# A change to a kernel

A Trainium2 kernel in raw Bass. Each change is traced through the code before it is run; then its result is given, and at the end why.

## The inputs

From the reference program:

~~~python
kernel_name = 'mk_vit_tower_d1_tok_img1024_r4_1e751f'
~~~

The reference program's inputs, by name, type and shape:

~~~text
x: float32 [2, 1, 1024, 256]
L0_tok_W1: float32 [256, 128]
L0_tok_b1: float32 [128]
L0_tok_W2: float32 [128, 1]
L0_tok_b2: float32 [1]
L0_attn_W_kv: float32 [256, 64]
L0_attn_g_kv: float32 [64]
L0_attn_W_kdec: float32 [64, 256]
L0_attn_W_vdec: float32 [64, 256]
L0_attn_W_q: float32 [256, 128]
L0_attn_W_qdec: float32 [128, 256]
L0_attn_W_krope: float32 [256, 512]
L0_attn_W_qrope: float32 [128, 512]
L0_attn_W_o: float32 [256, 256]
L0_ffn_gate_weight: float32 [8, 256]
L0_ffn_gate_up_proj: float32 [8, 512, 256]
L0_ffn_down_proj: float32 [8, 256, 256]
L0_ffn_similarity_matrix: float32 [8, 8]
~~~

## The kernel

This version passes the check below. Parts that the changes do not touch are left out, as marked.

~~~python
from contextlib import ExitStack
import concourse.bass as bass
from concourse import mybir
F32 = mybir.dt.float32
F32R = mybir.dt.float32r
BF16 = mybir.dt.bfloat16
ALU = mybir.AluOpType
ACT = mybir.ActivationFunctionType
AX = mybir.AxisListType
P = 128
B, T, D = 2, 1024, 256
TT = B * T // P
BT = T // P
DC = D // P
HEADS, CON, ROPE = 16, 16, 32
HD = CON + ROPE
J = 4
G = HEADS // J
KVR, QR = 64, 128
E, F = 8, 256
FC = F // P
TOKH = 128
W = 512
FULL = 256
NW = B * T // W
BIG = float(2 ** 100)
LOWEST = -3.0e38
class Chain:
    def __init__(self, eng, sem, base=0):
        self.eng, self.sem, self.base, self.n = eng, sem, base, 0
    def did(self, ins):
        self.n += 1
        ins.then_inc(self.sem, 1)
        return ins
    def settle(self):
        self.eng.wait_ge(self.sem, self.base + self.n)
def head_start(eng, *sems):
    for s in sems:
        eng.sem_inc(s, 1)
def three(pe, out, stat, mov, first=True, last=True):
    (sh, sl), (mh, ml) = stat, mov
    pe.matmul(out, sh, mh, start=first, stop=False)
    pe.matmul(out, sh, ml, start=False, stop=False)
    return pe.matmul(out, sl, mh, start=False, stop=last)
def prepare(nc, d, k):
    with ExitStack() as ctx:
        def sb(name, shape, dt=F32):
            return ctx.enter_context(nc.sbuf_tensor(name, shape, dt))
        def sem(name):
            return ctx.enter_context(nc.semaphore(name))
# ... lines 51 to 59 left out
        ex = sb("ex", [P, TT])
        rs = sb("rs", [P, TT])
        wt = sb("wt", [P, TT])
        stats = sb("stats", [P, TT, 6])
        mv = sb("mv", [P, TT, 2])
        ve = sb("ve", [P, TT])
        sd = sb("sd", [P, TT])
        rstd = sb("rstd", [P, TT])
        xn = xin
# ... lines 69 to 82 left out
        ps = [ctx.enter_context(nc.psum_tensor(f"pa{i}", [P, W], F32)) for i in range(8)]
# ... lines 84 to 87 left out
        diff_ready, exp_ready, var_ready, sd_ready = (sem(n) for n in ("diff_ready", "exp_ready", "var_ready", "sd_ready"))
        xn_ready, turned, xn_turned = (sem(n) for n in ("xn_ready", "turned", "xn_turned"))
# ... lines 90 to 93 left out
        dve_step, pool_step, mask_in = sem("dve_step"), sem("pool_step"), sem("mask_in")
        with nc.Block() as block:
            @block.sync
            def _(sp):
                for c in range(DC):
                    sp.dma_start(xT[:, c, :], d["xT"][c * P:(c + 1) * P, :]).then_inc(xT_in, 16)
                sp.dma_start(w1[:], d["W1"].rearrange("(c p) h -> p c h", p=P)).then_inc(tok_w_in, 16)
                sp.dma_start(b1[:], d["b1"].rearrange("(p a) -> p a", a=1)).then_inc(tok_w_in, 16)
                sp.dma_start(w2[:], d["W2"]).then_inc(tok_w_in, 16)
                sp.dma_start(b2[:], d["b2"].rearrange("(p a) -> p a", a=1).to_broadcast([P, 1])).then_inc(tok_w_in, 16)
                sp.dma_start(xin[:], d["x"].rearrange("(t p) e -> p t e", p=P)).then_inc(x_in, 16)
                sp.dma_start(wq[:], d["W_q"].rearrange("(c p) r -> p c r", p=P)).then_inc(low_w_in, 16)
                sp.dma_start(wkv[:], d["W_kv"].rearrange("(c p) r -> p c r", p=P)).then_inc(low_w_in, 16)
                sp.dma_start(gkv[:], d["g_kv"].rearrange("(a r) -> a r", a=1).to_broadcast([P, KVR])).then_inc(low_w_in, 16)
                sp.dma_start(wkr[:], d["W_krope"].rearrange("(c p) n -> p c n", p=P)).then_inc(dec_w_in, 16)
                sp.dma_start(wqx[:, :, 0:J * ROPE], d["W_qrope"].rearrange("p (g n) -> p g n", g=G)).then_inc(dec_w_in, 16)
                sp.dma_start(wqx[:, :, J * ROPE:J * HD], d["W_qdec"].rearrange("p (g n) -> p g n", g=G)).then_inc(dec_w_in, 16)
                for r in range(2):
                    rows = slice(r * KVR, (r + 1) * KVR)
                    sp.dma_start(wkx[rows, :, 0:J * CON], d["W_kdec"].rearrange("p (g n) -> p g n", g=G)).then_inc(dec_w_in, 16)
                    sp.dma_start(wkx[rows, :, J * CON:], d["W_vdec"].rearrange("p (g n) -> p g n", g=G)).then_inc(dec_w_in, 16)
                sp.dma_start(k["cos"][:], d["cos"].rearrange("(t p) r -> p t r", p=P)).then_inc(tab_in, 16)
                sp.dma_start(k["sin"][:], d["sin"].rearrange("(t p) r -> p t r", p=P)).then_inc(tab_in, 16)
                sp.wait_ge(tab_in, 32)
# ... lines 118 to 277 left out
def kvtmp(k, n):
    return k["kv"][:, n * W:(n + 1) * W]
def chunks():
    for t in range(BT):
        for ck in range(t // 4 + 1):
            yield t, ck, min(W, (t + 1) * P - ck * W)
def steps():
    for c in range(BT // 4):
        for kt in range(4 * c + 4):
            yield c, kt, max(0, kt - 4 * c) * P
CH = list(chunks())
ST = list(steps())
NC, NS = len(CH), len(ST)
RAWS = 4
TILES = ((0, 3), (3, 6), (6, 8), (8, 8))
VALUES = ((0, 3), (3, 5), (5, 9), (9, 12))
NV = len(VALUES)
def slot(tiles):
    first, after = tiles
# ... lines 297 to 313 left out
def attention(nc, k):
    with ExitStack() as ctx:
        def sb(name, shape, dt=F32):
            return ctx.enter_context(nc.sbuf_tensor(name, shape, dt))
        def sem(name):
            return ctx.enter_context(nc.semaphore(name))
        Q0, K0 = 2 * J * ROPE, 2 * J * ROPE + J * CON
        V0 = 2 * J * ROPE + 2 * J * CON
        SCALE = float(1.0 / (float(HD) ** 0.5))
# ... lines 323 to 329 left out
        mx = sb("mx", [P, 2, BT])
# ... lines 331 to 334 left out
        xn, qc, kv, vst, att = (k[n] for n in ("xn", "qc", "kv", "vst", "att"))
        ident, ident_b, mask_qk, mask_kq = (k[n] for n in ("ident", "ident_b", "mask_qk", "mask_kq"))
        prep = [ctx.enter_context(nc.psum_tensor(f"prep{i}", [P, W], F32)) for i in range(2)]
        mxp = [ctx.enter_context(nc.psum_tensor(f"mxp{i}", [P, W], F32)) for i in range(2)]
        sc = [ctx.enter_context(nc.psum_tensor(f"sc{i}", [P, W], F32)) for i in range(2)]
        acc = ctx.enter_context(nc.psum_tensor("acc", [P, W], F32))
        otr = ctx.enter_context(nc.psum_tensor("otr", [P, W], F32))
# ... lines 342 to 347 left out
        def next_half(g, b):
            return (g, 1) if b == 0 else (g + 1, 0)
# ... lines 350 to 376 left out
        with nc.Block() as block:
# ... lines 378 to 393 left out
                def turn(hd, j, b, hh, projected):
                    pe.wait_ge(raw_ready, projected)
                    pe.wait_ge(kst_ready, 1 + hd * 2 + hh)
                    for i in range(4):
                        last = pe.transpose(prep[0][0:2 * HD, i * P:(i + 1) * P],
                                            khl[:, b, 4 * hh + i, j].rearrange("p a r -> p (a r)").bitcast(F32), ident[:])
                    last.then_inc(k_turned, 1)
                    pe.wait_ge(qb_ready, 1 + hd * 2 + hh)
                    for i in range(4):
                        last = pe.transpose(prep[1][0:2 * HD, i * P:(i + 1) * P],
                                            qd[:, b, 4 * hh + i, j].rearrange("p a r -> p (a r)"), ident[:])
                    last.then_inc(q_turned, 1)
# ... lines 406 to 504 left out
            def _(act):
# ... lines 506 to 520 left out
                def operands(hd, r, hh):
# ... lines 522 to 526 left out
                    act.wait_ge(q_turned, 1 + hd * 2 + (hh + 1))
                    act.activation(qa[0:2 * HD, r, cols], prep[1][0:2 * HD, :], ACT.Copy).then_inc(qa_ready, 1)
                def max_rows(hd, r):
                    act.wait_ge(m_turned, hd * 2 + 1)
                    act.activation(qa[2 * HD:2 * HD + 2, r, 0:W], mxp[0][0:2, :], ACT.Copy).then_inc(mrow_ready, 1)
                def exponential(hd, u):
                    lo = ST[u][2]
# ... lines 534 to 536 left out
                    elif u >= 2:
                        act.wait_ge(av_done, 1 + hd * NV)
                    act.activation(prob[:, u, lo:W], sc[u % 2][:, lo:W], ACT.Exp, scale=SCALE).then_inc(exp_done, 1)
                def group(g, last):
                    for hd, half, j, b, events in slots(g, last):
# ... lines 542 to 564 left out
            def _(pool):
                with pool.Fori(0, G - 1) as g:
                    arrange(pool, pool_step, g * 2, g * 2 + 1, 1)
                    arrange(pool, pool_step, g * 2 + 1, g * 2 + 2, 0)
                arrange(pool, pool_step, 2 * G - 2, 2 * G - 1, 1)
            @block.vector
            def _(dve):
                def low_queries(hd, r, hh):
                    cols = slice(hh * W, (hh + 1) * W)
                    dve.wait_ge(qa_ready, hd * 2 + (hh + 1))
                    dve.tensor_tensor(qb[0:2 * HD, r, cols], prep[1][0:2 * HD, :],
                                      qa[0:2 * HD, r, cols].bitcast(F32), ALU.subtract).then_inc(qb_ready, 1)
                def maximum(hd, x):
                    t, ck, w = CH[x]
                    dve.wait_ge(max_ps, hd * NC + (x + 1))
                    dve.tensor_reduce(k["pmax"][:, ck, t:t + 1], mxp[x % 2][:, 0:w], AX.X, ALU.max).then_inc(max_taken, 1)
                def maxima(hd, r):
                    dve.wait_ge(max_taken, 1 + hd * NC + NC)
                    dve.tensor_tensor(mx[:, r], k["pmax"][:, 0, :], k["pmax"][:, 1, :], ALU.max).then_inc(dve_step, 1)
                    dve.wait_ge(dve_step, hd * 2 + 1)
                    dve.tensor_scalar(mcol[:, r, :, 0], mx[:, r], -1.0, None, ALU.mult).then_inc(dve_step, 1)
                    dve.wait_ge(dve_step, hd * 2 + 2)
                    dve.scalar_tensor_tensor(out=mcol[:, r, :, 1], in0=mx[:, r], scalar=-1.0,
                                             in1=mcol[:, r, :, 0].bitcast(F32), op0=ALU.mult, op1=ALU.subtract).then_inc(mcol_ready, 1)
                def max_rows(hd, r):
                    dve.wait_ge(m_turned, hd * 2 + 2)
                    dve.tensor_copy(qa[2 * HD:2 * HD + 2, r, W:2 * W], mxp[1][0:2, :]).then_inc(mrow2_ready, 1)
                def take_output(hd):
                    dve.wait_ge(av_done, 1 + hd * NV + NV)
                    dve.wait_ge(o_turned, 1 + hd)
                    dve.tensor_copy(osb[:], acc[:, 0:2 * P]).then_inc(o_taken, 1)
                def divide(hd, g, j, b):
                    dve.wait_ge(o_turned, 1 + hd + 1)
                    o = otr[:, 0:BT * 32].rearrange("p (t r) -> p t r", t=BT)
                    dve.wait_ge(att_ready, 1 + hd)
                    dve.reciprocal(rcp[:], o[:, :, CON]).then_inc(o_step, 1)
                    dve.wait_ge(o_step, hd + 1)
                    dst = att[:, b * BT:(b + 1) * BT, bass.ds((g * J + j) * CON, CON)]
                    dve.tensor_tensor(dst, o[:, :, 0:CON],
                                      rcp[:].rearrange("p (t a) -> p t a", a=1).to_broadcast([P, BT, CON]),
                                      ALU.mult).then_inc(att_ready, 1)
                def group(g, last):
                    for hd, half, j, b, events in slots(g, last):
# ... lines 608 to 630 left out
def experts(nc, d, k):
    with ExitStack() as ctx:
        def sb(name, shape, dt=F32):
            return ctx.enter_context(nc.sbuf_tensor(name, shape, dt))
        def sem(name):
            return ctx.enter_context(nc.semaphore(name))
        att, h, ident = k["att"], k["h"], k["ident"]
        wo = sb("wo", [P, DC, D])
        attT = sb("attT", [P, DC, B * T])
        stats = sb("stats2", [P, TT, 6])
        mv = sb("mv2", [P, TT, 2])
        ve = sb("ve2", [P, TT])
        sd = sb("sd2", [P, TT])
        rstd = sb("rstd2", [P, TT])
        xn = att
        yT = attT
        yh = sb("yh", [P, DC, B * T], F32R)
        yl = sb("yl", [P, DC, B * T], F32R)
        gw = sb("gw", [P, DC, E])
        gu = sb("gu", [P, 2, DC, 2 * F])
        dn = sb("dn", [P, 2, FC, D])
        guh = sb("guh", [P, 2, DC, 2 * F], F32R)
        gul = sb("gul", [P, 2, DC, 2 * F], F32R)
        dnh = sb("dnh", [P, 2, FC, D], F32R)
        dnl = sb("dnl", [P, 2, FC, D], F32R)
        sg = sb("sg", [P, 2, FC, W])
        hm = sb("hm", [P, 2, FC, W])
        hmh = sb("hmh", [P, 2, FC, W], F32R)
        hml = sb("hml", [P, 2, FC, W], F32R)
        R = {n: sb("r_" + n, [P, TT, E]) for n in ("lg", "ex", "p", "eq", "cd", "f1", "f2", "p2", "wd", "cb")}
        S = {n: sb("s_" + n, [P, TT]) for n in ("mx", "sum", "r", "m1", "m2", "c", "w1", "w2", "t")}
        rank = sb("rank", [P, E])
        M = {n: sb("m_" + n, [P, E, E]) for n in ("sim", "ms", "eq", "cd", "map", "id", "t")}
        V = {n: sb("v_" + n, [P, E]) for n in ("pres", "prim", "neg", "bs", "c", "go", "stay")}
        prod = sb("prod", [P, TT, E, E])
        ones = sb("ones", [P, P])
        iot = sb("iot", [P, E])
        ps = [ctx.enter_context(nc.psum_tensor(f"pc{i}", [P, W], F32)) for i in range(8)]
        (wo_in, gw_in, at_turned, at_ready, o_ps, h_ready, var_ready, sd_ready, xn_ready, y_turned, y_full, y_hi, y_lo,
         lg_ps, lg_max, ex_ready, pres_ready, pres_ps, cb_ready, w_split, gu_ps, sg_ready, hm_ready,
         hmh_ready, hml_ready, w_hi, dn_ps, acc_done, dve_step, pool_step, out_done, const2) = (sem(n) for n in (
             "wo_in", "gw_in", "at_turned", "at_ready", "o_ps", "h_ready", "var2_ready", "sd2_ready", "xn2_ready",
             "y_turned", "y_full", "y_hi", "y_lo", "lg_ps", "lg_max", "ex2_ready", "pres_ready", "pres_ps", "cb_ready",
             "w_split", "gu_ps", "sg_ready", "hm_ready", "hmh_ready", "hml_ready", "w_hi", "dn_ps",
             "acc_done", "dve2_step", "pool2_step", "out_done", "const2"))
        ex_in = [sem(f"ex_in{u}") for u in range(2)]
        with nc.Block() as block:
            @block.sync
            def _(sp):
                sp.dma_start(wo[:], d["W_o"].rearrange("(c p) n -> p c n", p=P)).then_inc(wo_in, 16)
                sp.dma_start(gw[:], d["gateT"].rearrange("(c p) e -> p c e", p=P)).then_inc(gw_in, 16)
                sp.dma_start(M["sim"][:].rearrange("p a b -> p (a b)"),
                             d["sim"].rearrange("a b -> (a b)").rearrange("(o n) -> o n", o=1).to_broadcast([P, E * E])).then_inc(gw_in, 16)
                with sp.Fori(0, E // 2) as e2:
                    for u in range(2):
                        e = e2 * 2 + u
                        sp.wait_ge(w_split, 1 + e2 * 2)
                        sp.dma_start(gu[:, u], d["guT"][bass.ds(e, 1)].rearrange("o (c p) f -> p (o c) f", p=P)).then_inc(ex_in[u], 16)
                        sp.dma_start(dn[:, u], d["dnT"][bass.ds(e, 1)].rearrange("o (c p) f -> p (o c) f", p=P)).then_inc(ex_in[u], 16)
                sp.wait_ge(acc_done, 1 + E * NW)
                sp.dma_start(d["out"].rearrange("(t p) e -> p t e", p=P), h[:]).then_inc(out_done, 16)
                sp.wait_ge(out_done, 16)
            @block.gpsimd
            def _(pool):
                pool.iota(iot[:], pattern=[[-1, E]], base=E, channel_multiplier=0,
                          allow_small_or_imprecise_dtypes=True).then_inc(pool_step, 1)
                pool.memset(M["id"][:], 0.0).then_inc(pool_step, 1)
                pool.wait_ge(pool_step, 2)
                pool.affine_select(out=M["id"][:], in_=M["id"][:], compare_op=ALU.not_equal, fill=1.0,
                                   base=0, pattern=[[1, E], [-1, E]], channel_multiplier=0).then_inc(const2, 1)
                pool.memset(ones[:], 1.0).then_inc(const2, 1)
                head_start(pool, w_split)
                with pool.Fori(0, E // 2) as e2:
                    for u in range(2):
                        e = e2 * 2 + u
                        pool.wait_ge(w_hi, e + 1)
                        pool.tensor_tensor(gul[:, u], gu[:, u], guh[:, u].bitcast(F32), ALU.subtract)
                        pool.tensor_tensor(dnl[:, u], dn[:, u], dnh[:, u].bitcast(F32), ALU.subtract).then_inc(w_split, 1)
            @block.tensor
            def _(pe):
                for n in range(NW):
                    for c in range(DC):
                        m = n * DC + c
                        if m >= 4:
                            pe.wait_ge(at_ready, m - 3)
                        for i in range(4):
                            last = pe.transpose(ps[m % 4][:, i * P:(i + 1) * P], att[:, 4 * n + i, c * P:(c + 1) * P], ident[:])
                        last.then_inc(at_turned, 1)
                pe.wait_ge(wo_in, 16)
                for t in range(TT):
                    pe.wait_ge(at_ready, (t // 4) * DC + 2)
                    if t >= 4:
                        pe.wait_ge(h_ready, t - 3)
                    for c in range(DC):
                        last = pe.matmul(ps[4 + t % 4][:, 0:D], attT[:, c, t * P:(t + 1) * P], wo[:, c, :], start=(c == 0), stop=(c == DC - 1))
                    last.then_inc(o_ps, 1)
                for n in range(NW):
                    pe.wait_ge(xn_ready, 4 * n + 4)
                    for c in range(DC):
                        m = n * DC + c
                        if m >= 4:
                            pe.wait_ge(y_lo, m - 3)
                        for i in range(4):
                            last = pe.transpose(ps[m % 4][:, i * P:(i + 1) * P], xn[:, 4 * n + i, c * P:(c + 1) * P], ident[:])
                        last.then_inc(y_turned, 1)
                pe.wait_ge(gw_in, 32)
                pe.wait_ge(y_full, NW * DC)
                for t in range(TT):
                    for c in range(DC):
                        last = pe.matmul(ps[4][:, t * E:(t + 1) * E], yT[:, c, t * P:(t + 1) * P], gw[:, c, :], start=(c == 0), stop=(c == DC - 1))
                last.then_inc(lg_ps, 1)
                pe.wait_ge(pres_ready, 1)
                pe.wait_ge(const2, 2)
                pe.matmul(ps[5][:, 0:E], ones[:], V["pres"][:], start=True, stop=True).then_inc(pres_ps, 1)
                pe.wait_ge(cb_ready, 1)
                pe.wait_ge(y_lo, NW * DC)
                def up(e, u, n):
                    it = e * NW + n
                    cols = slice(n * W, (n + 1) * W)
                    if n == 0:
                        pe.wait_ge(w_split, 1 + e + 1)
                    pe.wait_ge(hm_ready, 1 + it * FC)
                    for fc in range(FC):
                        for s in range(2):
                            f = slice(s * F + fc * P, s * F + (fc + 1) * P)
                            for c in range(DC):
                                last = three(pe, ps[2 * fc + s][:], (guh[:, u, c, f], gul[:, u, c, f]),
                                             (yh[:, c, cols], yl[:, c, cols]), c == 0, c == DC - 1)
                        last.then_inc(gu_ps, 1)
                def down(e, u, n):
                    it = e * NW + n
                    r = n % 2
                    pe.wait_ge(hml_ready, it * FC + FC)
                    pe.wait_ge(acc_done, 1 + it)
                    for i in range(4):
                        tok = slice(i * P, (i + 1) * P)
                        for fc in range(FC):
                            last = three(pe, ps[4 + i][:, 0:D], (hmh[:, r, fc, tok], hml[:, r, fc, tok]),
                                         (dnh[:, u, fc, :], dnl[:, u, fc, :]), fc == 0, fc == FC - 1)
                        last.then_inc(dn_ps, 1)
                def pair(e2, first):
                    for u in range(2):
                        for n in range(NW):
                            e = e2 * 2 + u
                            up(e, u, n)
                            if n:
                                down(e, u, n - 1)
                            elif not (first and u == 0):
                                down(e - 1, 1 - u, NW - 1)
                pair(0, True)
                with pe.Fori(1, E // 2) as e2:
                    pair(e2, False)
                down(E - 1, 1, NW - 1)
            @block.scalar
            def _(act):
                def high_weights(e2, u, first):
                    act.wait_ge(ex_in[u], e2 * 32 + 32)
                    if not first:
                        act.wait_ge(dn_ps, e2 * (8 * NW) + (u - 1) * (4 * NW))
                        act.wait_ge(w_split, 1 + e2 * 2 + (u - 1))
                    act.activation(guh[:, u], gu[:, u], ACT.Copy)
                    act.activation(dnh[:, u], dn[:, u], ACT.Copy).then_inc(w_hi, 1)
                for n in range(NW):
                    for c in range(DC):
                        m = n * DC + c
                        act.wait_ge(at_turned, m + 1)
                        act.activation(attT[:, c, n * W:(n + 1) * W], ps[m % 4][:], ACT.Copy).then_inc(at_ready, 1)
                act.wait_ge(var_ready, 1)
                act.activation(sd[:], ve[:], ACT.Sqrt).then_inc(sd_ready, 1)
                act.wait_ge(o_ps, TT)
                for n in range(NW):
                    for c in range(DC):
                        m = n * DC + c
                        cols = slice(n * W, (n + 1) * W)
                        act.wait_ge(y_turned, m + 1)
                        act.activation(yT[:, c, cols], ps[m % 4][:], ACT.Copy).then_inc(y_full, 1)
                        act.activation(yh[:, c, cols], ps[m % 4][:], ACT.Copy).then_inc(y_hi, 1)
                act.wait_ge(lg_max, 1)
                act.activation(R["ex"][:], R["lg"][:], ACT.Exp).then_inc(ex_ready, 1)
                def pair(e2, first, more):
                    for u in range(2):
                        for n in range(NW):
                            it = e2 * (2 * NW) + (u * NW + n)
                            r = n % 2
                            for fc in range(FC):
                                act.wait_ge(gu_ps, it * FC + (fc + 1))
                                act.activation(sg[:, r, fc, :], ps[2 * fc][:], ACT.Silu).then_inc(sg_ready, 1)
                            for fc in range(FC):
                                act.wait_ge(hm_ready, 1 + it * FC + (fc + 1))
                                act.activation(hmh[:, r, fc, :], hm[:, r, fc, :], ACT.Copy).then_inc(hmh_ready, 1)
                            if n == 2 and u == 0:
                                high_weights(e2, 1, first)
                            if n == 2 and u == 1 and more:
                                high_weights(e2 + 1, 0, False)
                high_weights(0, 0, True)
                pair(0, True, True)
                with act.Fori(1, E // 2 - 1) as e2:
                    pair(e2, False, True)
                pair(E // 2 - 1, False, False)
            @block.vector
            def _(dve):
                step = Chain(dve, dve_step)
                def did(ins):
                    step.did(ins)
                    step.settle()
                for t in range(TT):
                    dve.wait_ge(o_ps, t + 1)
                    dve.tensor_tensor(h[:, t, :], h[:, t, :], ps[4 + t % 4][:, 0:D], ALU.add).then_inc(h_ready, 1)
                dve.wait_ge(h_ready, TT)
                for t in range(TT):
                    step.did(dve.bn_stats(stats[:, t, :], h[:, t, :]))
                step.settle()
                for t in range(TT):
                    step.did(dve.bn_aggr(mv[:, t, :], stats[:, t, :]))
                step.settle()
                dve.tensor_scalar(ve[:], mv[:, :, 1], 1e-5, None, ALU.add).then_inc(var_ready, 1)
                dve.wait_ge(sd_ready, 1)
                did(dve.reciprocal(rstd[:], sd[:]))
                dve.wait_ge(at_turned, NW * DC)
                for t in range(TT):
                    dve.tensor_scalar(xn[:, t, :], h[:, t, :], mv[:, t, 0:1], rstd[:, t:t + 1],
                                      ALU.subtract, ALU.mult).then_inc(xn_ready, 1)
                for n in range(NW):
                    for c in range(DC):
                        m = n * DC + c
                        cols = slice(n * W, (n + 1) * W)
                        dve.wait_ge(y_hi, m + 1)
                        dve.tensor_tensor(yl[:, c, cols], ps[m % 4][:], yh[:, c, cols].bitcast(F32), ALU.subtract).then_inc(y_lo, 1)
                def wide(s):
                    return S[s][:].rearrange("p (t a) -> p t a", a=1).to_broadcast([P, TT, E])
                def each(v):
                    return v[:].rearrange("p (a e) -> p a e", a=1).to_broadcast([P, TT, E])
                dve.wait_ge(lg_ps, 1)
                lg = ps[4][:, 0:TT * E].rearrange("p (t e) -> p t e", e=E)
                did(dve.tensor_reduce(S["mx"][:], lg, AX.X, ALU.max))
                dve.tensor_tensor(R["lg"][:], lg, wide("mx"), ALU.subtract).then_inc(lg_max, 1)
                dve.wait_ge(ex_ready, 1)
                did(dve.tensor_reduce(S["sum"][:], R["ex"][:], AX.X, ALU.add))
                did(dve.reciprocal(S["r"][:], S["sum"][:]))
                did(dve.tensor_tensor(R["p"][:], R["ex"][:], wide("r"), ALU.mult))
                dve.wait_ge(const2, 2)
                def largest(src, m, f):
                    did(dve.tensor_reduce(S[m][:], R[src][:], AX.X, ALU.max))
                    did(dve.tensor_tensor(R["eq"][:], R[src][:], wide(m), ALU.is_equal))
                    did(dve.tensor_tensor(R["cd"][:], R["eq"][:], each(iot), ALU.mult))
                    did(dve.tensor_reduce(S["c"][:], R["cd"][:], AX.X, ALU.max))
                    did(dve.tensor_tensor(R[f][:], each(iot), wide("c"), ALU.is_equal))
                largest("p", "m1", "f1")
                did(dve.scalar_tensor_tensor(out=R["p2"][:], in0=R["f1"][:], scalar=-2.0, in1=R["p"][:], op0=ALU.mult, op1=ALU.add))
                dve.tensor_reduce(V["pres"][:], R["f1"][:].rearrange("p t e -> p e t"), AX.X, ALU.add).then_inc(pres_ready, 1)
                largest("p2", "m2", "f2")
                did(dve.tensor_tensor(S["t"][:], S["m1"][:], S["m2"][:], ALU.add))
                did(dve.tensor_scalar(S["t"][:], S["t"][:], 1e-12, None, ALU.max))
                did(dve.reciprocal(S["r"][:], S["t"][:]))
# ... lines 885 to 889 left out
                def over_i(v):
                    return v[:].rearrange("p (a e) -> p a e", a=1).to_broadcast([P, E, E])
                def over_j(v):
                    return v[:].rearrange("p (e a) -> p e a", a=1).to_broadcast([P, E, E])
                dve.wait_ge(pres_ps, 1)
                dve.wait_ge(gw_in, 32)
                did(dve.tensor_scalar(V["prim"][:], ps[5][:, 0:E], 0.5, None, ALU.is_ge))
                did(dve.tensor_scalar(V["neg"][:], V["prim"][:], -LOWEST, LOWEST, ALU.mult, ALU.add))
                did(dve.tensor_tensor(M["ms"][:], M["sim"][:], over_i(V["prim"]), ALU.mult))
                did(dve.tensor_tensor(M["ms"][:], M["ms"][:], over_i(V["neg"]), ALU.add))
# ... lines 900 to 912 left out
                step.settle()
                dve.tensor_reduce(R["cb"][:], prod[:], AX.X, ALU.add).then_inc(cb_ready, 1)
                dve.wait_ge(cb_ready, 1)
                head_start(dve, hm_ready, acc_done)
                def gated(it, r):
                    for fc in range(FC):
                        dve.wait_ge(sg_ready, it * FC + (fc + 1))
                        dve.tensor_tensor(hm[:, r, fc, :], sg[:, r, fc, :], ps[2 * fc + 1][:], ALU.mult).then_inc(hm_ready, 1)
                    for fc in range(FC):
                        dve.wait_ge(hmh_ready, it * FC + (fc + 1))
                        dve.tensor_tensor(hml[:, r, fc, :], hm[:, r, fc, :], hmh[:, r, fc, :].bitcast(F32), ALU.subtract).then_inc(hml_ready, 1)
                def add_down(it, e, n):
                    for i in range(4):
                        t = 4 * n + i
                        dve.wait_ge(dn_ps, it * 4 + (i + 1))
                        last = dve.scalar_tensor_tensor(out=h[:, t, :], in0=ps[4 + i][:, 0:D],
                                                        scalar=R["cb"][:, t, bass.ds(e, 1)], in1=h[:, t, :],
                                                        op0=ALU.mult, op1=ALU.add)
                    last.then_inc(acc_done, 1)
                def pair(e2, first):
                    for u in range(2):
                        for n in range(NW):
                            it = e2 * (2 * NW) + (u * NW + n)
                            gated(it, n % 2)
                            if n:
                                add_down(it - 1, e2 * 2 + u, n - 1)
                            elif not (first and u == 0):
                                add_down(it - 1, e2 * 2 + (u - 1), NW - 1)
                pair(0, True)
                with dve.Fori(1, E // 2) as e2:
                    pair(e2, False)
                add_down(E * NW - 1, E - 1, NW - 1)
def tower(nc, d):
    with ExitStack() as ctx:
        def sb(name, shape, dt=F32):
            return ctx.enter_context(nc.sbuf_tensor(name, shape, dt))
# ... lines 949 to 951 left out
            "ident": sb("ident", [P, P]), "ident_b": sb("ident_b", [P, P], BF16),
# ... lines 953 to 955 left out
        with ExitStack() as inner:
            def sbi(name, shape, dt=F32):
                return inner.enter_context(nc.sbuf_tensor(name, shape, dt))
# ... lines 959 to 973 left out
_WEIGHTS = ['L0_tok_W1', 'L0_tok_b1', 'L0_tok_W2', 'L0_tok_b2', 'L0_attn_W_kv', 'L0_attn_g_kv', 'L0_attn_W_kdec',
            'L0_attn_W_vdec', 'L0_attn_W_q', 'L0_attn_W_qdec', 'L0_attn_W_krope', 'L0_attn_W_qrope', 'L0_attn_W_o']
def kernel(**inputs):
# ... lines 977 to 994 left out
    d = {n: nc.dram_tensor("in_" + n, a.shape, mybir.dt.from_np(a.dtype), kind="ExternalInput").ap()
         for n, a in arrays.items()}
    d["out"] = nc.dram_tensor("out_h", (B * T, D), F32, kind="ExternalOutput").ap()
# ... lines 998 to 1001 left out
~~~

## The check

Each version is built for the chip and then run in the instruction-level simulator with its race detector on. The run must end, and the outputs must be finite and agree with the reference within bounds. A version can fail by a data race, a semaphore race, a deadlock, NaN or inf, wrong values, a read of memory that it has not written, or a refusal by the build. The simulator fills memory that was never written with NaN and refuses most reads of bytes that still belong to an earlier tile.

## Change 1, to the kernel above

~~~diff
--- before.py
+++ after.py
@@ -646,7 +646,8 @@
         yT = attT
         yh = sb("yh", [P, DC, B * T], F32R)
         yl = sb("yl", [P, DC, B * T], F32R)
-        gw = sb("gw", [P, DC, E])
+        gw = sb("gw", [P, DC, 32])
+        lgs = sb("lgs", [P, W])
         gu = sb("gu", [P, 2, DC, 2 * F])
         dn = sb("dn", [P, 2, FC, D])
         guh = sb("guh", [P, 2, DC, 2 * F], F32R)
@@ -666,19 +667,23 @@
         ones = sb("ones", [P, P])
         iot = sb("iot", [P, E])
         ps = [ctx.enter_context(nc.psum_tensor(f"pc{i}", [P, W], F32)) for i in range(8)]
+        def quarter(i):
+            return ps[4 + i // 2][:, (i % 2) * D:(i % 2 + 1) * D]
         (wo_in, gw_in, at_turned, at_ready, o_ps, h_ready, var_ready, sd_ready, xn_ready, y_turned, y_full, y_hi, y_lo,
          lg_ps, lg_max, ex_ready, pres_ready, pres_ps, cb_ready, w_split, gu_ps, sg_ready, hm_ready,
-         hmh_ready, hml_ready, w_hi, dn_ps, acc_done, dve_step, pool_step, out_done, const2) = (sem(n) for n in (
+         hmh_ready, hml_ready, w_hi, dn_ps, acc_done, dve_step, pool_step, out_done, const2, gw_zero, gw_ready, lg_raw, lg_taken) = (sem(n) for n in (
              "wo_in", "gw_in", "at_turned", "at_ready", "o_ps", "h_ready", "var2_ready", "sd2_ready", "xn2_ready",
              "y_turned", "y_full", "y_hi", "y_lo", "lg_ps", "lg_max", "ex2_ready", "pres_ready", "pres_ps", "cb_ready",
              "w_split", "gu_ps", "sg_ready", "hm_ready", "hmh_ready", "hml_ready", "w_hi", "dn_ps",
-             "acc_done", "dve2_step", "pool2_step", "out_done", "const2"))
+             "acc_done", "dve2_step", "pool2_step", "out_done", "const2",
+             "gw_zero", "gw_ready", "lg_raw", "lg_taken"))
         ex_in = [sem(f"ex_in{u}") for u in range(2)]
         with nc.Block() as block:
             @block.sync
             def _(sp):
                 sp.dma_start(wo[:], d["W_o"].rearrange("(c p) n -> p c n", p=P)).then_inc(wo_in, 16)
-                sp.dma_start(gw[:], d["gateT"].rearrange("(c p) e -> p c e", p=P)).then_inc(gw_in, 16)
+                sp.wait_ge(gw_zero, 1)
+                sp.dma_start(gw[:, :, 0:E], d["gateT"].rearrange("(c p) e -> p c e", p=P)).then_inc(gw_ready, 16)
                 sp.dma_start(M["sim"][:].rearrange("p a b -> p (a b)"),
                              d["sim"].rearrange("a b -> (a b)").rearrange("(o n) -> o n", o=1).to_broadcast([P, E * E])).then_inc(gw_in, 16)
                 with sp.Fori(0, E // 2) as e2:
@@ -692,6 +697,7 @@
                 sp.wait_ge(out_done, 16)
             @block.gpsimd
             def _(pool):
+                pool.memset(gw[:], 0.0).then_inc(gw_zero, 1)
                 pool.iota(iot[:], pattern=[[-1, E]], base=E, channel_multiplier=0,
                           allow_small_or_imprecise_dtypes=True).then_inc(pool_step, 1)
                 pool.memset(M["id"][:], 0.0).then_inc(pool_step, 1)
@@ -700,12 +706,20 @@
                                    base=0, pattern=[[1, E], [-1, E]], channel_multiplier=0).then_inc(const2, 1)
                 pool.memset(ones[:], 1.0).then_inc(const2, 1)
                 head_start(pool, w_split)
-                with pool.Fori(0, E // 2) as e2:
+                def low_weights(e, u):
+                    pool.wait_ge(w_hi, e + 1)
+                    pool.tensor_tensor(gul[:, u], gu[:, u], guh[:, u].bitcast(F32), ALU.subtract)
+                    pool.tensor_tensor(dnl[:, u], dn[:, u], dnh[:, u].bitcast(F32), ALU.subtract).then_inc(w_split, 1)
+                low_weights(0, 0)
+                for n in range(NW):
+                    for c in range(DC):
+                        cols = slice(n * W, (n + 1) * W)
+                        pool.wait_ge(y_hi, n * DC + (c + 1))
+                        pool.tensor_tensor(yl[:, c, cols], yT[:, c, cols], yh[:, c, cols].bitcast(F32), ALU.subtract).then_inc(y_lo, 1)
+                low_weights(1, 1)
+                with pool.Fori(1, E // 2) as e2:
                     for u in range(2):
-                        e = e2 * 2 + u
-                        pool.wait_ge(w_hi, e + 1)
-                        pool.tensor_tensor(gul[:, u], gu[:, u], guh[:, u].bitcast(F32), ALU.subtract)
-                        pool.tensor_tensor(dnl[:, u], dn[:, u], dnh[:, u].bitcast(F32), ALU.subtract).then_inc(w_split, 1)
+                        low_weights(e2 * 2 + u, u)
             @block.tensor
             def _(pe):
                 for n in range(NW):
@@ -717,38 +731,47 @@
                             last = pe.transpose(ps[m % 4][:, i * P:(i + 1) * P], att[:, 4 * n + i, c * P:(c + 1) * P], ident[:])
                         last.then_inc(at_turned, 1)
                 pe.wait_ge(wo_in, 16)
-                for t in range(TT):
-                    pe.wait_ge(at_ready, (t // 4) * DC + 2)
-                    if t >= 4:
-                        pe.wait_ge(h_ready, t - 3)
-                    for c in range(DC):
-                        last = pe.matmul(ps[4 + t % 4][:, 0:D], attT[:, c, t * P:(t + 1) * P], wo[:, c, :], start=(c == 0), stop=(c == DC - 1))
-                    last.then_inc(o_ps, 1)
-                for n in range(NW):
+                def residual(n):
+                    for t in range(4 * n, 4 * n + 4):
+                        pe.wait_ge(at_ready, n * DC + 2)
+                        if t >= 4 and t % 2 == 0:
+                            pe.wait_ge(h_ready, t - 2)
+                        for c in range(DC):
+                            last = pe.matmul(quarter(t % 4), attT[:, c, t * P:(t + 1) * P], wo[:, c, :], start=(c == 0), stop=(c == DC - 1))
+                        last.then_inc(o_ps, 1)
+                def turn(n):
                     pe.wait_ge(xn_ready, 4 * n + 4)
                     for c in range(DC):
                         m = n * DC + c
-                        if m >= 4:
-                            pe.wait_ge(y_lo, m - 3)
+                        if m >= 2:
+                            pe.wait_ge(y_hi, m - 1)
                         for i in range(4):
-                            last = pe.transpose(ps[m % 4][:, i * P:(i + 1) * P], xn[:, 4 * n + i, c * P:(c + 1) * P], ident[:])
+                            last = pe.transpose(ps[6 + m % 2][:, i * P:(i + 1) * P], xn[:, 4 * n + i, c * P:(c + 1) * P], ident[:])
                         last.then_inc(y_turned, 1)
-                pe.wait_ge(gw_in, 32)
-                pe.wait_ge(y_full, NW * DC)
-                for t in range(TT):
+                def logits():
+                    pe.wait_ge(gw_ready, 16)
+                    pe.wait_ge(y_hi, NW * DC)
                     for c in range(DC):
-                        last = pe.matmul(ps[4][:, t * E:(t + 1) * E], yT[:, c, t * P:(t + 1) * P], gw[:, c, :], start=(c == 0), stop=(c == DC - 1))
-                last.then_inc(lg_ps, 1)
-                pe.wait_ge(pres_ready, 1)
-                pe.wait_ge(const2, 2)
-                pe.matmul(ps[5][:, 0:E], ones[:], V["pres"][:], start=True, stop=True).then_inc(pres_ps, 1)
-                pe.wait_ge(cb_ready, 1)
-                pe.wait_ge(y_lo, NW * DC)
+                        for n in range(NW):
+                            last = pe.matmul(ps[6][32 * n:32 * n + 32, :], gw[:, c, :], yT[:, c, n * W:(n + 1) * W],
+                                             start=(c == 0), stop=(c == DC - 1))
+                    last.then_inc(lg_raw, 1)
+                def turn_logits():
+                    pe.wait_ge(lg_taken, 1)
+                    for i in range(4):
+                        last = pe.transpose(ps[7][:, i * P:(i + 1) * P], lgs[:, i * P:(i + 1) * P], ident[:])
+                    last.then_inc(lg_ps, 1)
+                def presence():
+                    pe.wait_ge(pres_ready, 1)
+                    pe.wait_ge(const2, 2)
+                    pe.matmul(ps[6][:, 0:E], ones[:], V["pres"][:], start=True, stop=True).then_inc(pres_ps, 1)
                 def up(e, u, n):
                     it = e * NW + n
                     cols = slice(n * W, (n + 1) * W)
                     if n == 0:
                         pe.wait_ge(w_split, 1 + e + 1)
+                    if isinstance(e, int) and e == 0:
+                        pe.wait_ge(y_lo, DC * (n + 1))
                     pe.wait_ge(hm_ready, 1 + it * FC)
                     for fc in range(FC):
                         for s in range(2):
@@ -765,7 +788,7 @@
                     for i in range(4):
                         tok = slice(i * P, (i + 1) * P)
                         for fc in range(FC):
-                            last = three(pe, ps[4 + i][:, 0:D], (hmh[:, r, fc, tok], hml[:, r, fc, tok]),
+                            last = three(pe, quarter(i), (hmh[:, r, fc, tok], hml[:, r, fc, tok]),
                                          (dnh[:, u, fc, :], dnl[:, u, fc, :]), fc == 0, fc == FC - 1)
                         last.then_inc(dn_ps, 1)
                 def pair(e2, first):
@@ -773,10 +796,23 @@
                         for n in range(NW):
                             e = e2 * 2 + u
                             up(e, u, n)
+                            if first and u == 0 and n == 0:
+                                turn(2)
+                                turn(3)
+                                logits()
+                            elif first and u == 0 and n == 1:
+                                turn_logits()
+                            elif first and u == 0 and n == 2:
+                                presence()
                             if n:
                                 down(e, u, n - 1)
                             elif not (first and u == 0):
                                 down(e - 1, 1 - u, NW - 1)
+                for n in range(3):
+                    residual(n)
+                turn(0)
+                residual(3)
+                turn(1)
                 pair(0, True)
                 with pe.Fori(1, E // 2) as e2:
                     pair(e2, False)
@@ -795,34 +831,51 @@
                         m = n * DC + c
                         act.wait_ge(at_turned, m + 1)
                         act.activation(attT[:, c, n * W:(n + 1) * W], ps[m % 4][:], ACT.Copy).then_inc(at_ready, 1)
-                act.wait_ge(var_ready, 1)
-                act.activation(sd[:], ve[:], ACT.Sqrt).then_inc(sd_ready, 1)
-                act.wait_ge(o_ps, TT)
-                for n in range(NW):
+                def deviation(n):
+                    act.wait_ge(var_ready, n + 1)
+                    act.activation(sd[:, 4 * n:4 * n + 4], ve[:, 4 * n:4 * n + 4], ACT.Sqrt).then_inc(sd_ready, 1)
+                def high_tokens(n):
+                    act.wait_ge(o_ps, 4 * n + 4)
                     for c in range(DC):
                         m = n * DC + c
                         cols = slice(n * W, (n + 1) * W)
                         act.wait_ge(y_turned, m + 1)
-                        act.activation(yT[:, c, cols], ps[m % 4][:], ACT.Copy).then_inc(y_full, 1)
-                        act.activation(yh[:, c, cols], ps[m % 4][:], ACT.Copy).then_inc(y_hi, 1)
-                act.wait_ge(lg_max, 1)
-                act.activation(R["ex"][:], R["lg"][:], ACT.Exp).then_inc(ex_ready, 1)
+                        act.activation(yT[:, c, cols], ps[6 + m % 2][:], ACT.Copy)
+                        act.activation(yh[:, c, cols], ps[6 + m % 2][:], ACT.Copy).then_inc(y_hi, 1)
+                def silus(it, r):
+                    for fc in range(FC):
+                        act.wait_ge(gu_ps, it * FC + (fc + 1))
+                        act.activation(sg[:, r, fc, :], ps[2 * fc][:], ACT.Silu).then_inc(sg_ready, 1)
+                def high_hidden(it, r):
+                    for fc in range(FC):
+                        act.wait_ge(hm_ready, 1 + it * FC + (fc + 1))
+                        act.activation(hmh[:, r, fc, :], hm[:, r, fc, :], ACT.Copy).then_inc(hmh_ready, 1)
                 def pair(e2, first, more):
                     for u in range(2):
                         for n in range(NW):
                             it = e2 * (2 * NW) + (u * NW + n)
-                            r = n % 2
-                            for fc in range(FC):
-                                act.wait_ge(gu_ps, it * FC + (fc + 1))
-                                act.activation(sg[:, r, fc, :], ps[2 * fc][:], ACT.Silu).then_inc(sg_ready, 1)
-                            for fc in range(FC):
-                                act.wait_ge(hm_ready, 1 + it * FC + (fc + 1))
-                                act.activation(hmh[:, r, fc, :], hm[:, r, fc, :], ACT.Copy).then_inc(hmh_ready, 1)
+                            silus(it, n % 2)
+                            if first and u == 0 and n == 1:
+                                act.wait_ge(lg_max, 1)
+                                act.activation(R["ex"][:], R["lg"][:], ACT.Exp).then_inc(ex_ready, 1)
+                            if first and u == 0 and n == 0:
+                                high_tokens(2)
+                                high_tokens(3)
+                            high_hidden(it, n % 2)
+                            if first and u == 0 and n == 0:
+                                act.wait_ge(lg_raw, 1)
+                                act.activation(lgs[:], ps[6][:], ACT.Copy).then_inc(lg_taken, 1)
                             if n == 2 and u == 0:
                                 high_weights(e2, 1, first)
                             if n == 2 and u == 1 and more:
                                 high_weights(e2 + 1, 0, False)
                 high_weights(0, 0, True)
+                deviation(0)
+                deviation(1)
+                high_tokens(0)
+                deviation(2)
+                high_tokens(1)
+                deviation(3)
                 pair(0, True, True)
                 with act.Fori(1, E // 2 - 1) as e2:
                     pair(e2, False, True)
@@ -833,37 +886,58 @@
                 def did(ins):
                     step.did(ins)
                     step.settle()
-                for t in range(TT):
-                    dve.wait_ge(o_ps, t + 1)
-                    dve.tensor_tensor(h[:, t, :], h[:, t, :], ps[4 + t % 4][:, 0:D], ALU.add).then_inc(h_ready, 1)
-                dve.wait_ge(h_ready, TT)
-                for t in range(TT):
-                    step.did(dve.bn_stats(stats[:, t, :], h[:, t, :]))
-                step.settle()
-                for t in range(TT):
-                    step.did(dve.bn_aggr(mv[:, t, :], stats[:, t, :]))
-                step.settle()
-                dve.tensor_scalar(ve[:], mv[:, :, 1], 1e-5, None, ALU.add).then_inc(var_ready, 1)
-                dve.wait_ge(sd_ready, 1)
-                did(dve.reciprocal(rstd[:], sd[:]))
-                dve.wait_ge(at_turned, NW * DC)
-                for t in range(TT):
-                    dve.tensor_scalar(xn[:, t, :], h[:, t, :], mv[:, t, 0:1], rstd[:, t:t + 1],
-                                      ALU.subtract, ALU.mult).then_inc(xn_ready, 1)
-                for n in range(NW):
-                    for c in range(DC):
-                        m = n * DC + c
-                        cols = slice(n * W, (n + 1) * W)
-                        dve.wait_ge(y_hi, m + 1)
-                        dve.tensor_tensor(yl[:, c, cols], ps[m % 4][:], yh[:, c, cols].bitcast(F32), ALU.subtract).then_inc(y_lo, 1)
+                def add_attention(n):
+                    for t in range(4 * n, 4 * n + 4):
+                        dve.wait_ge(o_ps, t + 2 - t % 2)
+                        dve.tensor_tensor(h[:, t, :], h[:, t, :], quarter(t % 4), ALU.add).then_inc(h_ready, 1)
+                add_attention(0)
+                for n in range(NW):
+                    tiles = range(4 * n, 4 * n + 4)
+                    dve.wait_ge(h_ready, 4 * n + 4)
+                    for t in tiles:
+                        step.did(dve.bn_stats(stats[:, t, :], h[:, t, :]))
+                    step.settle()
+                    for t in tiles:
+                        step.did(dve.bn_aggr(mv[:, t, :], stats[:, t, :]))
+                    step.settle()
+                    dve.tensor_scalar(ve[:, 4 * n:4 * n + 4], mv[:, 4 * n:4 * n + 4, 1], 1e-5, None, ALU.add).then_inc(var_ready, 1)
+                    if n + 1 < NW:
+                        add_attention(n + 1)
+                    dve.wait_ge(sd_ready, n + 1)
+                    did(dve.reciprocal(rstd[:, 4 * n:4 * n + 4], sd[:, 4 * n:4 * n + 4]))
+                    if n == 0:
+                        dve.wait_ge(at_turned, NW * DC)
+                    for t in tiles:
+                        dve.tensor_scalar(xn[:, t, :], h[:, t, :], mv[:, t, 0:1], rstd[:, t:t + 1],
+                                          ALU.subtract, ALU.mult).then_inc(xn_ready, 1)
+                def gated(it, r):
+                    for fc in range(FC):
+                        dve.wait_ge(sg_ready, it * FC + (fc + 1))
+                        dve.tensor_tensor(hm[:, r, fc, :], sg[:, r, fc, :], ps[2 * fc + 1][:], ALU.mult).then_inc(hm_ready, 1)
+                    for fc in range(FC):
+                        dve.wait_ge(hmh_ready, it * FC + (fc + 1))
+                        dve.tensor_tensor(hml[:, r, fc, :], hm[:, r, fc, :], hmh[:, r, fc, :].bitcast(F32), ALU.subtract).then_inc(hml_ready, 1)
+                def add_down(it, e, n):
+                    for i in range(4):
+                        t = 4 * n + i
+                        dve.wait_ge(dn_ps, it * 4 + (i + 2 - i % 2))
+                        last = dve.scalar_tensor_tensor(out=h[:, t, :], in0=quarter(i),
+                                                        scalar=R["cb"][:, t, bass.ds(e, 1)], in1=h[:, t, :],
+                                                        op0=ALU.mult, op1=ALU.add)
+                    last.then_inc(acc_done, 1)
+                head_start(dve, hm_ready, acc_done)
+                gated(0, 0)
                 def wide(s):
                     return S[s][:].rearrange("p (t a) -> p t a", a=1).to_broadcast([P, TT, E])
                 def each(v):
                     return v[:].rearrange("p (a e) -> p a e", a=1).to_broadcast([P, TT, E])
                 dve.wait_ge(lg_ps, 1)
-                lg = ps[4][:, 0:TT * E].rearrange("p (t e) -> p t e", e=E)
-                did(dve.tensor_reduce(S["mx"][:], lg, AX.X, ALU.max))
-                dve.tensor_tensor(R["lg"][:], lg, wide("mx"), ALU.subtract).then_inc(lg_max, 1)
+                lg = ps[7][:].rearrange("p (i n e) -> p n i e", n=NW, e=32)[:, :, :, 0:E]
+                def by_bank(v):
+                    return v.rearrange("p (n i) e -> p n i e", n=NW)
+                did(dve.tensor_copy(by_bank(R["p2"][:]), lg))
+                did(dve.tensor_reduce(S["mx"][:], R["p2"][:], AX.X, ALU.max))
+                dve.tensor_tensor(R["lg"][:], R["p2"][:], wide("mx"), ALU.subtract).then_inc(lg_max, 1)
                 dve.wait_ge(ex_ready, 1)
                 did(dve.tensor_reduce(S["sum"][:], R["ex"][:], AX.X, ALU.add))
                 did(dve.reciprocal(S["r"][:], S["sum"][:]))
@@ -878,6 +952,9 @@
                 largest("p", "m1", "f1")
                 did(dve.scalar_tensor_tensor(out=R["p2"][:], in0=R["f1"][:], scalar=-2.0, in1=R["p"][:], op0=ALU.mult, op1=ALU.add))
                 dve.tensor_reduce(V["pres"][:], R["f1"][:].rearrange("p t e -> p e t"), AX.X, ALU.add).then_inc(pres_ready, 1)
+                gated(1, 1)
+                dve.wait_ge(dn_ps, 4)
+                gated(2, 0)
                 largest("p2", "m2", "f2")
                 did(dve.tensor_tensor(S["t"][:], S["m1"][:], S["m2"][:], ALU.add))
                 did(dve.tensor_scalar(S["t"][:], S["t"][:], 1e-12, None, ALU.max))
@@ -892,8 +969,8 @@
                 def over_j(v):
                     return v[:].rearrange("p (e a) -> p e a", a=1).to_broadcast([P, E, E])
                 dve.wait_ge(pres_ps, 1)
-                dve.wait_ge(gw_in, 32)
-                did(dve.tensor_scalar(V["prim"][:], ps[5][:, 0:E], 0.5, None, ALU.is_ge))
+                dve.wait_ge(gw_in, 16)
+                did(dve.tensor_scalar(V["prim"][:], ps[6][:, 0:E], 0.5, None, ALU.is_ge))
                 did(dve.tensor_scalar(V["neg"][:], V["prim"][:], -LOWEST, LOWEST, ALU.mult, ALU.add))
                 did(dve.tensor_tensor(M["ms"][:], M["sim"][:], over_i(V["prim"]), ALU.mult))
                 did(dve.tensor_tensor(M["ms"][:], M["ms"][:], over_i(V["neg"]), ALU.add))
@@ -913,30 +990,18 @@
                 step.settle()
                 dve.tensor_reduce(R["cb"][:], prod[:], AX.X, ALU.add).then_inc(cb_ready, 1)
                 dve.wait_ge(cb_ready, 1)
-                head_start(dve, hm_ready, acc_done)
-                def gated(it, r):
-                    for fc in range(FC):
-                        dve.wait_ge(sg_ready, it * FC + (fc + 1))
-                        dve.tensor_tensor(hm[:, r, fc, :], sg[:, r, fc, :], ps[2 * fc + 1][:], ALU.mult).then_inc(hm_ready, 1)
-                    for fc in range(FC):
-                        dve.wait_ge(hmh_ready, it * FC + (fc + 1))
-                        dve.tensor_tensor(hml[:, r, fc, :], hm[:, r, fc, :], hmh[:, r, fc, :].bitcast(F32), ALU.subtract).then_inc(hml_ready, 1)
-                def add_down(it, e, n):
-                    for i in range(4):
-                        t = 4 * n + i
-                        dve.wait_ge(dn_ps, it * 4 + (i + 1))
-                        last = dve.scalar_tensor_tensor(out=h[:, t, :], in0=ps[4 + i][:, 0:D],
-                                                        scalar=R["cb"][:, t, bass.ds(e, 1)], in1=h[:, t, :],
-                                                        op0=ALU.mult, op1=ALU.add)
-                    last.then_inc(acc_done, 1)
                 def pair(e2, first):
                     for u in range(2):
                         for n in range(NW):
                             it = e2 * (2 * NW) + (u * NW + n)
+                            if first and u == 0 and n < 3:
+                                if n:
+                                    add_down(n - 1, 0, n - 1)
+                                continue
                             gated(it, n % 2)
                             if n:
                                 add_down(it - 1, e2 * 2 + u, n - 1)
-                            elif not (first and u == 0):
+                            else:
                                 add_down(it - 1, e2 * 2 + (u - 1), NW - 1)
                 pair(0, True)
                 with dve.Fori(1, E // 2) as e2:
~~~

### Trace

1. The diff, hunk by hunk.
- Buffers: `gw` grows to [P, DC, 32]; `lgs` [P, W] is new; `quarter(i)` names halves of `ps[4]` and `ps[5]`; semaphores `gw_zero`, `gw_ready`, `lg_raw`, `lg_taken` are new.
- SP: waits `gw_zero`, loads `gw[:, :, 0:E]` onto `gw_ready`; `gw_in` now ends at 16.
- Pool: memset of `gw`; `yl` moves here, read from `yT`; the weight loop is peeled.
- PE: `residual` in banks 4 and 5, `turn` in 6 and 7, `logits` in 6, `turn_logits` in 7, `presence` in 6; all are mixed into the first expert.
- ACT: `deviation`, `high_tokens`, the `lgs` copy and `Exp` are interleaved; `y_full` is no longer used.
- DVE: layer norm per block of four tiles, `gated(0..2)` moved ahead, waits for `dn_ps` and `o_ps` rounded to pairs.

2. Can PE and DVE meet in one bank in `residual`? t=0,1 use bank 4 and t=2,3 use bank 5. DVE waits `o_ps, t + 2 - t % 2`: 2,2,4,4. PE at t=4 waits `h_ready` 2, at t=6 4, at t=14 12. Both halves of a bank are therefore written before a read, and both read before a rewrite. The second half's `start` clears bits over the whole bank, but the first half's c=1 matmul was already issued, and matmuls complete in order. Data is not cleared.

3. Layer norm across engines, in issue order.
- PE: residual 0,1,2, `turn(0)`, residual 3, `turn(1)`.
- DVE: add 0; var 1, add 1, xn 0-3; var 2, add 2, xn 4-7; var 3, add 3, xn 8-11; var 4, xn 12-15.
- ACT: weights, deviation 0 and 1, tokens 0, deviation 2, tokens 1, deviation 3.
`turn(0)` needs `xn_ready` 4, hence `sd_ready` 1 and `o_ps` 8, both earlier. DVE's add 3 needs `o_ps` 16; `residual(3)` needs only `turn(0)` done and `h_ready` up to 14, which add 3's own first pair supplies. `deviation(3)` needs var 4, after xn 8-11, which needs `sd_ready` 3, given before tokens 1. No cycle. ACT's `high_weights(0, 0, True)` needs SP, which needs the Pool memset and `head_start`; neither waits on ACT.

4. Is `xn = att` or `yT = attT` overwritten too soon? DVE waits `at_turned, NW * DC` at n=0 before any xn. ACT writes `yT` columns of block n only after `act.wait_ge(o_ps, 4 * n + 4)`, when `residual(n)` has finished reading them. Statistics use `h_ready, 4 * n + 4` and `step.settle()`; `ve`, `sd` and `rstd` slices are disjoint. Those lines close it.

5. Banks 6 and 7 in `turn`. m=2 waits `y_hi` 1, m=5 waits 4, m=7 waits 6: each is m-1, the reader of the same bank two turns before. `y_hi` sits on the second ACT copy; the `yT` copy before it has no increment. The Trainium skill, on PSUM, gives the ScalarE queue as strict FIFO, so the second copy's completion covers the first.

6. Pool and the first `up`. Pool gives `w_split` 2 after `w_hi` 1, then `y_lo` 1..8 after `y_hi` 1..8, then expert 1. `up(0,0,n)` waits `w_split` 2 and `y_lo` 2,4,6,8. For n=0 `y_hi` 2 suffices, which tokens 0 supplied. Its operands are all in SBUF (`yT`, `yh`), as GpSimd requires. `w_hi` 2 comes from ACT at n=2; `up(1,1,0)` waits `w_split` 3, given by `low_weights(1, 1)`. In the hardware loop `isinstance(e, int)` only selects the wait for a Python integer; at e=0 it is one.

7. Does the interleaving stop at n=0? PE does up 0, turn 2, turn 3, logits. ACT does silus 0, tokens 2, tokens 3, hidden 0, then waits `lg_raw`. DVE finishes xn 16, then `head_start` and `gated(0, 0)`. `up` 0 needs `hm_ready` 1 from `head_start`; DVE needs `hmh_ready` 1 and 2 from hidden 0, which follows tokens 3, fed by turns 2 and 3. `logits` needs `y_hi` 8, already supplied. All advance.

8. The logits matmul. Stationary is [128, 32], moving [128, 512], output `ps[6][32 * n:32 * n + 32, :]`: one bank, n=0..3 starting at 0,32,64,96. The skill's TensorE page permits output starts at those four partitions, and the PSUM page clears bits per bank and written quadrant. So c=1 of quadrant 0 still finds its bits after the starts of quadrants 1-3. Columns 8..31 of `gw` are zeros from the memset, ordered before the DMA by `gw_zero`. All 128 output partitions are written before ACT copies them to `lgs`.

9. Layout. `lgs[32n+e, j]` is token 512n+j. After transpose i, `ps[7][p, 128i+32n+e]` is token 512n+128i+p, tile 4n+i. The view `"p (i n e) -> p n i e"` cut to 0:E, copied into `"p (n i) e -> p n i e"`, puts it at tile 4n+i. For n=3, i=2 the column is 352+e and the tile is 14: right. `R["p2"]` is scratch, rewritten only after `ex_ready`.

10. n=1 and n=2. PE: up 1 (`hm_ready` 3), `turn_logits` (`lg_taken` 1), down 0 (`hml_ready` 2, `acc_done` 1). ACT: silus 1, waits `lg_max`, `Exp`, hidden 1. DVE: `lg_ps`, `lg_max`, `ex_ready`, `pres_ready`, `gated(1, 1)`. Then DVE waits `dn_ps` 4, from down 0, and runs `gated(2, 0)`, which needs up 2 (`hm_ready` 5) and hidden 2. PE: `presence` (`pres_ready`), then down 1 waits `acc_done` 2. DVE meanwhile needs `pres_ps`, already issued, finishes `cb` and does `add_down(0, 0, 0)`. No cycle.

11. Slot reuse. `gated(2, 0)` overwrites `hm[:, 0]` and `hml[:, 0]`, and ACT then overwrites `hmh[:, 0]`; down 0 reads the last two. `dve.wait_ge(dn_ps, 4)` precedes all three, since ACT's hidden 2 waits `hm_ready` 6. `gated(3, 1)` follows `add_down(1, 0, 1)`, which waits `dn_ps` up to 8. `sg[:, 0]` is rewritten after ACT observed `hm_ready` 3.

12. The removed `cb_ready` wait on PE: it kept down off banks still read. `lg` is now in 7 and presence in 6, neither written later. Down's first write to 4 and 5 follows `head_start`, a sequencer increment, but DVE had waited `h_ready` 16 before it. Banks 0-3 were released by `at_ready` 8 in `residual(3)`.

13. `add_down`: i=0,1 wait dn 4it+2 and i=2,3 wait 4it+4, so each bank is complete. PE's next down waits `acc_done` 1+it. Counts: add 0 gives 2, add 1 gives 3; down 2 waits 3. The final `E * NW` adds still total 1+32 for SP. The `continue` skips it 0-2 once each.

14. Presence writes `ps[6]` after `lg_taken` 1, waited in `turn_logits`. `gw_in` 16 covers `sim` alone. SBUF grows by 2,240 bytes; the outer total cannot be formed. Lines 885-889 and 900-912 are left out.

15. No fault follows from the printed lines. The riskiest new access is the four-quadrant accumulation in bank 6, in particular the output at partition 96, closed by the per-quadrant zero region and `start=(c == 0)`. Next is the early `gated(2, 0)`, closed by `dve.wait_ge(dn_ps, 4)`. The residual doubt is a builder check on the column-tiled fp32 matmul. The forecast is a pass.

Verdict before the run: it passes the check (chance of passing: 83 in 100).

### Result

The version passed the check.

## Why change 1 passed

A near version failed with a data race:

~~~text
PsumBankConflict: PSUM bank conflict (core 0): DVE READ(pc4) and the earlier PE WRITE(pc4) both use PSUM bank 4, partitions 0-31, and nothing orders them: the earlier instruction is PE instruction #4436 and engine DVE is only synchronized with PE instructions through #4434.
Prior Instruction I-18684 :  PE Matmult out=[dt.float32@pc4_set+256:[[512, 128], [1, 256]]] in=[dt.float32@wo_set+256:[[512, 128], [1, 256]], dt.float32@attT_set+2176:[[4096, 128], [1, 128]]] start_tensor_calc=False stop_tensor_calc=True tile_size=(128, 128) tile_position=(0, 0)  update:S[o_ps]++1
[cut]
~~~

From that version to this one:

~~~diff
--- before.py
+++ after.py
@@ -735,6 +735,6 @@
                     for t in range(4 * n, 4 * n + 4):
                         pe.wait_ge(at_ready, n * DC + 2)
-                        if t >= 4:
-                            pe.wait_ge(h_ready, t - 3)
+                        if t >= 4 and t % 2 == 0:
+                            pe.wait_ge(h_ready, t - 2)
                         for c in range(DC):
                             last = pe.matmul(quarter(t % 4), attT[:, c, t * P:(t + 1) * P], wo[:, c, :], start=(c == 0), stop=(c == DC - 1))
@@ -889,5 +889,5 @@
                 def add_attention(n):
                     for t in range(4 * n, 4 * n + 4):
-                        dve.wait_ge(o_ps, t + 1)
+                        dve.wait_ge(o_ps, t + 2 - t % 2)
                         dve.tensor_tensor(h[:, t, :], h[:, t, :], quarter(t % 4), ALU.add).then_inc(h_ready, 1)
                 add_attention(0)
@@ -921,5 +921,5 @@
                     for i in range(4):
                         t = 4 * n + i
-                        dve.wait_ge(dn_ps, it * 4 + (i + 1))
+                        dve.wait_ge(dn_ps, it * 4 + (i + 2 - i % 2))
                         last = dve.scalar_tensor_tensor(out=h[:, t, :], in0=quarter(i),
                                                         scalar=R["cb"][:, t, bass.ds(e, 1)], in1=h[:, t, :],
~~~

The riskiest change is the packing of two tiles into one bank: `quarter(i)` returns `ps[4 + i // 2]`, so t=0 and t=1 share `pc4`. In the passing kernel each of four tiles had its own bank, `ps[4 + t % 4]`, and the wait `o_ps, t + 1` was enough.

The deciding rule, in the message and in the PSUM page alike, is that two engines may not use one bank and quadrant unordered, even at disjoint columns.

The near version kept `dve.wait_ge(o_ps, t + 1)`. The prior instruction writes `pc4_set+256` from `attT_set+2176`, which is 2048+128: c=1 of tile 1. DVE was synchronized only through #4434, while #4436 was tile 1's last matmul. The read is likely that of tile 0 after `o_ps` 1.

Here `o_ps, t + 2 - t % 2` gives 2, 2, 4, 4, so the bank is complete before either read. For the reverse direction, `pe.wait_ge(h_ready, t - 2)` at even t makes PE wait for both reads: 2 at t=4, 4 at t=6. The old `t - 3` gave only 1 at t=4, with tile 1 possibly unread; that alone was not run. `dn_ps, it * 4 + (i + 2 - i % 2)` does the same for `down`, and `acc_done` guards its rewrites.

On a chip. No chip run of this version is shown, and a pass in the simulator leaves that open.

The trace in hindsight. The forecast was right. Step 2 decided it, and step 13 did the same for `add_down`; both closed the hazard that the near version's message shows.

Step 3 is false where it says `residual(3)` needs "`h_ready` up to 14, which add 3's own first pair supplies". At t=12 the wait is 10 and at t=14 it is 12, so the most is 12. `add_attention(2)`, tiles 8 to 11, supplies it. The absence of a cycle still holds. Step 1 is too broad where it says of the PE pieces that "all are mixed into the first expert": the four `residual` calls, `turn(0)` and `turn(1)` are issued before `pair(0, True)`, as step 3 lists them, and only `turn(2)`, `turn(3)`, `logits`, `turn_logits` and `presence` fall inside it.

The pass settles the doubt in step 15 about the builder and the column-tiled fp32 matmul, for the build and the simulator only. Step 14 names the left-out lines without resting a count on them.

To carry over. When two tiles that had separate PSUM banks are packed into halves of one bank, check that the reader waits until every half is written and the writer waits until every half is read; disjoint columns do not separate engines.
